# A change to a kernel

A Trainium2 kernel in raw Bass. Each change is traced through the code before it is run; then its result is given, and at the end why.

## The inputs

The reference program's inputs, by name, type and shape:

~~~text
x: float32 [4, 512, 512]
ctx_2048: float32 [4, 512, 512]
L0_ffn_Wr: float32 [512, 8]
L0_ffn_Wg: float32 [8, 512, 512]
L0_ffn_Wu: float32 [8, 512, 512]
L0_ffn_Wd: float32 [8, 512, 512]
~~~

## The kernel

This version passes the check below. Parts that the changes do not touch are left out, as marked.

~~~python
from contextlib import ExitStack
import concourse.bass as bass
from concourse import mybir
F32 = mybir.dt.float32
F32R = mybir.dt.float32r
BF16 = mybir.dt.bfloat16
I32 = mybir.dt.int32
U32 = mybir.dt.uint32
ALU = mybir.AluOpType
ACT = mybir.ActivationFunctionType
AX_X = mybir.AxisListType.X
ds = bass.ds
P = 128
B, S, D = 4, 512, 512
E, F, TOPK = 8, 512, 2
KC = D // P
# ... lines 17 to 34 stand in the diff
    def __init__(self, eng, sem, per, i, before=0):
        self.eng, self.sem, self.per, self.start, self.n = eng, sem, per, before + i * per, 0
    def add(self, ins):
        ins.then_inc(self.sem, 1)
        self.n += 1
    def sync(self):
        self.eng.wait_ge(self.sem, self.start + self.n)
    def sync_alone(self, wait_alone):
        wait_alone(self.eng, self.sem, self.start + self.n)
    def link(self, ins):
        self.add(ins)
        self.sync()
    def close(self):
        assert self.n == self.per, (self.n, self.per)
def xattn_moe(nc, x, ctx_in, Wr, Wg, Wu, Wd, out):
    with ExitStack() as ctx:
        def sb(name, shape, dt):
            return ctx.enter_context(nc.sbuf_tensor(name, shape, dt))
        def sem(name):
            return ctx.enter_context(nc.semaphore(name))
        x1 = sb("x1", [P, NT, DW], F32)
# ... lines 56 to 64 left out
        wraw = sb("wraw", [P, 2, KC, F], F32)
        cxq = sb("cxq", [P, 2 * TB, D], F32)
        x1T = sb("x1T", [P, 2, KC, P], F32)
        rows = sb("rows", [P, DW], F32)
        rown = sb("rown", [P, D], F32)
        hid = sb("hid", [P, D], F32)
        sg = sb("sg", [P, D], F32)
        yt = sb("yt", [P, D], F32)
        rT = sb("rT", [P, 2, KC, P], F32R)
        hT = sb("hT", [P, 2, KC, P], F32R)
        zero = sb("zero", [P, DW], F32)
        wr = sb("wr", [P, KC, E], F32)
# ... lines 77 to 82 stand in the diff
        alti = sb("alti", [P, E], I32)
        io = sb("io", [P, 64], F32)
        alt = sb("alt", [P, E], F32)
# ... lines 86 to 92 stand in the diff
        eps = sb("eps", [P, 1], F32)
        table_pull = sb("table_pull", [P, 1], F32)
        stats = sb("stats", [P, 2, NT, 6], F32)
        mv = sb("mv", [P, 2, NT, 2], F32)
        sd = sb("sd", [P, 2, NT], F32)
        rstd = sb("rstd", [P, NT], F32)
        nmr = sb("nmr", [P, NT], F32)
# ... lines 100 to 110 left out
        selb = sb("selb", [P, NT, E], BF16)
        place = sb("place", [P, TB, E], F32)
        picked = sb("picked", [P, 2, TB, E], F32)
        slot_i = sb("slot_i", [P, 2, NT], I32)
# ... lines 115 to 123 stand in the diff
        small = sb("small", [P, 6, NT], F32)
        ctxq = (cxq[:, 0:TB, :], ctx_odd)
# ... lines 126 to 139 stand in the diff
        ps_cmax, ps_spread, ps_wr = ps_at[0], ps_at[1], ps[7]
        def part(b, half):
            return (TB * b, TB) if b + 1 < B else (TB * b + HB * half, HB)
        def parts_before(b, half):
            return b + half
        def part_bank(b, half):
            return ps[7] if b + 1 < B else ps[2] if half else ps[0]
        def logits_of(b, half):
            return part_bank(b, half)[:, 0:part(b, half)[1] * E]
        def ranks_of(b, half):
# ... lines 150 to 156 stand in the diff
        x_loaded = [[sem(f"x_loaded{b}{h}") for h in range(2)] for b in range(B)]
# ... lines 158 to 164 stand in the diff
        ctx_rounded, x_rounded = sem("ctx_rounded"), sem("x_rounded")
        x_scaled, x_quant, xq_ready = sem("x_scaled"), sem("x_quant"), sem("xq_ready")
        ln1_var, ln1_sd, ln1_ready, ln1_done = sem("ln1_var"), sem("ln1_sd"), sem("ln1_ready"), sem("ln1_done")
        cT_formed, cT_ready = sem("cT_formed"), sem("cT_ready")
        xT_formed, xT_ready = sem("xT_formed"), sem("xT_ready")
        attn_done, x1_ready, x1_stats = sem("attn_done"), sem("x1_ready"), sem("x1_stats")
# ... lines 171 to 173 left out
        chosen, ranks_done, slots_ready = sem("chosen"), sem("ranks_done"), sem("slots_ready")
        scattered = [sem("scattered_even"), sem("scattered_odd")]
# ... lines 176 to 178 left out
        table_ready = sem("table_ready")
        padded, rows_loaded, rows_ready = sem("padded"), sem("rows_loaded"), sem("rows_ready")
        rT_formed, rT_high, rT_low = sem("rT_formed"), sem("rT_high"), sem("rT_low")
# ... lines 182 to 197 stand in the diff
        def table_value(eng, column, low, high=NTILE):
            return eng.value_load(tab[0:1, column:column + 1], min_val=low, max_val=high)
        def pad_expert(eng, e):
            pad = eng.value_load(tab[0:1, T_PAD + e:T_PAD + e + 1], min_val=0, max_val=ZROW - P)
            eng.dma_start(grouped[ds(pad, P), :], zero[:, :]).then_inc(padded, 16)
        block = ctx.enter_context(nc.Block())
        @block.sync
        def _(sp):
# ... lines 206 to 217 left out
            sp.dma_start(wr[:, :, :], Wr.rearrange("(k p) e -> p k e", p=P)).then_inc(wr_loaded, 16)
# ... lines 219 to 222 left out
            for b in range(2, B):
                for h in range(2):
                    load_x(b, h)
# ... lines 226 to 236 stand in the diff
            sp.wait_ge(padded, 16 * (E + 1))
            sp.wait_ge(table_ready, 1)
            sp.wait_ge(scattered[0], 16 * NT)
            sp.wait_ge(scattered[1], 16 * NT)
            def load_rows(t):
                row = sp.value_load(tab[0:1, ds(T_ROW + t, 1)], min_val=0, max_val=ZROW)
                sp.dma_start(rows[:, :], grouped[ds(row, P), :]).then_inc(rows_loaded, 16)
            def store_result(t):
# ... lines 245 to 257 stand in the diff
            with sp.Fori(1, NFULL - 1) as t:
                rows_and_result(t)
            with sp.Fori(NFULL - 1, NTILE - 1) as t:
                with sp.If(t + 1 < tiles_):
# ... lines 262 to 272 stand in the diff
            nc.gpsimd.memset(before[:, :], 1.0).then_inc(pool_set, 1)
            nc.gpsimd.memset(ones[:, :], 1.0).then_inc(pool_set, 1)
# ... lines 275 to 284 stand in the diff
                                    base=0, pattern=[[1, P]], channel_multiplier=-1).then_inc(masks_ready, 1)
            nc.gpsimd.affine_select(out=lead[:, :, :], in_=lead[:, :, :], compare_op=ALU.is_gt, fill=0.0,
                                    base=0, pattern=[[1, E], [-1, E]], channel_multiplier=0).then_inc(masks_ready, 1)
            def load_weights(e, m, stage):
                src = weights[m][ds(e, 1)].rearrange("a (k p) f -> p (a k) f", p=P)
                pool.dma_start(wraw[:, stage, :, :], src).then_inc(w_loaded[stage], 16)
            def split_weights(e, m, slot_, stage, nth):
                wait_alone(pool, w_loaded[stage], 16 * (nth + 1))
                high, low = wsplit[:, slot_, m, 0, :, :], wsplit[:, slot_, m, 1, :, :]
                nc.gpsimd.tensor_scalar(high, wraw[:, stage, :, :], 1.0, 1.0, ALU.mult, ALU.mult).then_inc(w_split, 1)
                pool.wait_ge(w_split, 4 * e + (1, 3, 4)[m])
                nc.gpsimd.tensor_tensor(low, wraw[:, stage, :, :], high.bitcast(F32),
                                        ALU.subtract).then_inc((w_split, w_first_two, w_ready)[m], 1)
# ... lines 298 to 300 left out
                    wait_alone(pool, w_first_two, e + 1)
                else:
                    wait_alone(pool, w_ready, e + 1)
# ... lines 304 to 309 stand in the diff
                        nc.gpsimd.indirect_dma_start(
                            grouped[:, :], bass.IndirectOffsetOnAxis(ap=slot_i[:, c, t:t + 1], axis=0),
                            x1[:, t, :], None).then_inc(scattered[t % 2], 16)
            pool.wait_ge(x_loaded[1][1], 16)
# ... lines 314 to 323 stand in the diff
            scatter(2, 0)
            scatter(3, 0)
            scatter(3, 1)
# ... lines 327 to 333 stand in the diff
            load_weights(2, 0, 1)
            split_weights(1, 2, 1, 0, 2)
            load_weights(2, 1, 0)
            def expert(e, slot_, nth0, nth1, first_stage, load_next):
                free = pool.value_load(tab[0:1, ds(T_FREE + e - 2, 1)], min_val=1, max_val=NTILE + 1)
# ... lines 339 to 347 left out
                if load_next:
                    load_weights(e + 1, 1, a)
# ... lines 350 to 370 stand in the diff
                nc.scalar.activation(sd[:, which, first:first + n], mv[:, which, first:first + n, 1], ACT.Sqrt,
                                     bias=eps[:, :]).then_inc(done, 1)
# ... lines 373 to 375 left out
            def ln1(b, j):
# ... lines 377 to 380 left out
                nc.scalar.activation(xn[:, b % 2, j, :], x1[:, t, 0:D], ACT.Identity, bias=nmr[:, t:t + 1],
                                     scale=rstd[:, t:t + 1]).then_inc(ln1_done, 1)
            def ln2_deviation(b, half):
                act.wait_ge(ln2_var, 2 * b + half + 1)
                deviation(1, TB * b + HB * half, HB, ln2_sd)
            def scale_blocks(buf, h, factors, done):
# ... lines 387 to 390 left out
                last.then_inc(done, 1)
            def magnitude(buf, mag, h, done):
                nc.scalar.activation(mag[:, HB * h:HB * h + HB, :], buf[:, HB * h:HB * h + HB, :], ACT.Abs,
                                     scale=MAG_SCALE).then_inc(done, 1)
# ... lines 395 to 403 left out
            def dequantise_x(b, h):
                act.wait_ge(x_rounded, 2 * b + h + 1)
                scale_blocks(xn[:, b % 2, :, :], h, xsc[:, b % 2, :], xq_ready)
            def turned_ctx(b, k):
                act.wait_ge(cT_formed, KC * b + k + 1)
                if b >= 2 and k == 0:
                    act.wait_ge(attn_done, TB * (b - 1))
# ... lines 411 to 414 left out
            def turned_x(b, j):
                act.wait_ge(xT_formed, TB * b + j + 1)
                if b >= 1:
                    act.wait_ge(attn_done, TB * (b - 1) + j + 1)
                nc.scalar.activation(xT[:, j, :, :], ps_xT[:, :].rearrange("p (k c) -> p k c", c=P),
                                     ACT.Copy).then_inc(xT_ready, 1)
            def turned_x1(b, j):
# ... lines 422 to 425 left out
                nc.scalar.activation(x1T[:, j % 2, :, :], ps_x1T[j % 2][:, :].rearrange("p (k c) -> p k c", c=P),
                                     ACT.Copy).then_inc(x1T_ready, 1)
            act.wait_ge(consts_ready, 1)
# ... lines 429 to 533 left out
            ln2_deviation(3, 1)
            turned_x1(3, 3)
# ... lines 536 to 545 stand in the diff
                                     ACT.Copy).then_inc(rT_high, 1)
            def silu(t):
                act.wait_ge(up_done, 2 * t + 1)
                nc.scalar.activation(sg[:, :], ps_g[:, :], ACT.Silu).then_inc(silu_done, 1)
            def high_hid(t):
                act.wait_ge(hT_formed, t + 1)
                nc.scalar.activation(hT[:, 0, :, :], ps_hT[:, :].rearrange("p (k c) -> p k c", c=P),
                                     ACT.Copy).then_inc(hT_high, 1)
            def result(t, first=False):
# ... lines 555 to 579 stand in the diff
            with act.Fori(2, NFULL) as t:
                tile(t)
            with act.Fori(NFULL, NTILE) as t:
                with act.If(t < tiles_):
                    tile(t)
            result(table_value(act, T_LAST + 1, NFULL - 1, NTILE - 1))
# ... lines 586 to 600 stand in the diff
            dve.wait_ge(dve_const, 8)
            def experts(ap, n=TB):
                return ap.unsqueeze(1).broadcast_to([P, n, E])
            def blocks(buf, h):
                return buf[:, HB * h:HB * h + HB, :].rearrange("p t (k c) -> p (t k) c", c=P)
# ... lines 606 to 609 left out
            def centre_router():
                dve.wait_ge(wr_summed, 1)
                V.tensor_tensor(wr[:, :, :], wr[:, :, :], ps_wr[:, 0:E].unsqueeze(1).broadcast_to([P, KC, E]),
                                ALU.subtract).then_inc(wr_centred, 1)
# ... lines 614 to 619 left out
            def ctx_maximum(b):
# ... lines 621 to 623 left out
                V.tensor_scalar(cdiag[:, b % 2, :], ident[0:NB, 0:NB], top, None, ALU.mult).then_inc(cmax_diag, 1)
            def ctx_scales(b):
# ... lines 626 to 628 left out
                V.reciprocal(cinv[:, b % 2, :], csc[:, b % 2, :]).then_inc(ctx_scaled, 1)
            def quantise_ctx(b, h):
                dve.wait_ge(ctx_scaled, b + 1)
                V.tensor_tensor(blocks(ctxq[b % 2], h), blocks(ctxq[b % 2], h), spread(cinv[:, b % 2, :], h),
                                ALU.mult).then_inc(ctx_quant, 1)
            def to_grid(c, buf, mag, h, rounded):
                v, m = buf[:, HB * h:HB * h + HB, :], mag[:, HB * h:HB * h + HB, :]
                c.link(V.scalar_tensor_tensor(v, m, MAG_FLOOR, v, ALU.max, ALU.add))
                V.scalar_tensor_tensor(v, m, MAG_FLOOR, v, ALU.max, ALU.subtract).then_inc(rounded, 1)
# ... lines 638 to 643 left out
            def dequantise_x(b, h):
                dve.wait_ge(x_rounded, 2 * b + h + 1)
                V.tensor_tensor(blocks(xn[:, b % 2, :, :], h), blocks(xn[:, b % 2, :, :], h), spread(xsc[:, b % 2, :], h),
                                ALU.mult).then_inc(xq_ready, 1)
# ... lines 648 to 651 left out
            def x_scales(b):
# ... lines 653 to 655 left out
                V.reciprocal(xinv[:, b % 2, :], xsc[:, b % 2, :]).then_inc(x_scaled, 1)
            def ln1_stats(b, h):
                dve.wait_ge(x_loaded[b][h], 16)
                for t in range(TB * b + HB * h, TB * b + HB * h + HB):
                    V.bn_stats(stats[:, 0, t, :], x1[:, t, 0:D]).then_inc(in_stats, 1)
# ... lines 661 to 668 left out
            def ln1_scale(b):
# ... lines 670 to 672 left out
                V.scalar_tensor_tensor(nmr[:, w], mv[:, 0, w, 0], -1.0, rstd[:, w], ALU.mult, ALU.mult).then_inc(ln1_ready, 1)
            def add_attention(b, j):
                t = TB * b + j
                dve.wait_ge(attn_done, t + 1)
                V.tensor_tensor(x1[:, t, 0:D], ps_at[j % 2][:, :], x1[:, t, 0:D], ALU.add).then_inc(x1_ready, 1)
            def x1_stats_of(b, j):
                t = TB * b + j
                dve.wait_ge(x1_ready, t + 1)
                V.bn_stats(stats[:, 1, t, :], x1[:, t, 0:D]).then_inc(x1_stats, 1)
# ... lines 682 to 685 left out
            def ln2_scale(b, half):
                w = slice(TB * b + HB * half, TB * b + HB * half + HB)
                dve.wait_ge(ln2_sd, 2 * b + half + 1)
                Chain(dve, in_ln2, 1, 2 * b + half).link(V.reciprocal(x1[:, w, C_RSTD], sd[:, 1, w]))
                V.scalar_tensor_tensor(x1[:, w, C_NMR], mv[:, 1, w, 0], -1.0, x1[:, w, C_RSTD],
                                       ALU.mult, ALU.mult).then_inc(ln2_ready, 1)
            def choose(b, half):
                first, n = part(b, half)
# ... lines 694 to 696 left out
                dve.wait_ge(logits_done, first + n)
# ... lines 698 to 703 left out
                V.tensor_scalar(selb[:, w, :], rank[:, 0:n, :], float(TOPK), None, ALU.is_lt).then_inc(chosen, 1)
                r.add(V.tensor_tensor(oh_all[:, :, w, :], rank[:, 0:n, :].unsqueeze(1).broadcast_to([P, 2, n, E]),
                                      io[:, 0:2].unsqueeze(2).unsqueeze(3).broadcast_to([P, 2, n, E]), ALU.is_equal))
                r.close()
            def give_slots(b, half):
                first, n = part(b, half)
# ... lines 710 to 715 stand in the diff
                r.link(V.tensor_tensor(picked[:, :, 0:n, :], oh_all[:, :, w, :],
                                       place[:, 0:n, :].unsqueeze(1).broadcast_to([P, 2, n, E]), ALU.mult))
                r.link(V.tensor_reduce(slot_f[:, :, w], picked[:, :, 0:n, :], AX_X, ALU.add))
                V.tensor_copy(slot_i[:, :, w], slot_f[:, :, w]).then_inc(slots_ready, 1)
                r.close()
# ... lines 721 to 837 left out
            n_tiles, upto, base = (count[:, i, :] for i in range(3))
            t = Chain(dve, dve_t, 15, 0)
            dve.wait_ge(counts_done, 1)
            V.tensor_tensor(tab[:, T_PAD:T_PAD + E], ps_count[:, 0:E], cape[:, :], ALU.add).then_inc(pads_ready, 1)
            t.link(V.tensor_tensor(over, ps_count[:, 0:E].unsqueeze(2).broadcast_to([P, E, NT]),
                                   rowstep[:, 0:NT].unsqueeze(1).broadcast_to([P, E, NT]), ALU.is_gt))
            t.link(V.tensor_reduce(n_tiles, over, AX_X, ALU.add))
            t.link(V.tensor_tensor(below, upto_mask[:, :, :], n_tiles.unsqueeze(1).broadcast_to([P, E, E]), ALU.mult))
            t.link(V.tensor_reduce(upto, below, AX_X, ALU.add))
# ... lines 847 to 895 stand in the diff
                V.tensor_tensor(rT[:, 1, :, :], ps_rT[:, :].rearrange("p (k c) -> p k c", c=P),
                                rT[:, 0, :, :].bitcast(F32), ALU.subtract).then_inc(rT_low, 1)
            def gate(t):
                dve.wait_ge(up_done, 2 * t + 2)
                dve.wait_ge(silu_done, t + 1)
                V.tensor_tensor(hid[:, :], ps_u[:, :], sg[:, :], ALU.mult).then_inc(hid_ready, 1)
            def low_hid(t):
                dve.wait_ge(hT_high, t + 1)
# ... lines 904 to 910 stand in the diff
            def tile(t):
                gate(t)
                low_rows(t + 1)
                low_hid(t)
            tiles_ = table_value(dve, T_TILES, NFULL)
            with dve.Fori(1, NFULL) as t:
                tile(t)
# ... lines 918 to 937 stand in the diff
                pe.wait_ge(wr_loaded, 16)
                for k in range(KC):
# ... lines 940 to 971 left out
            def attention(b, j):
                if j == 0:
                    pe.wait_ge(cT_ready, KC * (b + 1))
                    pe.wait_ge(cmax_diag, min(b + 2, B))
                if j == 1:
                    pe.wait_ge(ctx_scaled, min(b + 2, B))
# ... lines 978 to 983 left out
                last.then_inc(attn_done, 1)
# ... lines 985 to 992 left out
            def logits(b, j):
                t = TB * b + j
                half = int(b + 1 == B and j >= HB)
                first, n = part(b, half)
# ... lines 997 to 1001 left out
                if j == 0 and b == B - 1:
                    pe.wait_ge(cT_ready, KC * B)
                if half and t == first:
                    pe.wait_ge(xT_ready, NT)
# ... lines 1006 to 1009 left out
            def ranks(b, half):
                first, n = part(b, half)
                to = ranks_of(b, half)
                pe.wait_ge(chosen, parts_before(b, half) + 1)
# ... lines 1014 to 1019 left out
                for t in range(first):
                    last = nc.tensor.matmul(to.rearrange("p (t e) -> p t e", e=E), ones[:, :],
                                            selb[:, t, :].unsqueeze(1).broadcast_to([P, n, E]),
                                            start=False, stop=(t == first - 1))
                last.then_inc(ranks_done, 1)
            def counts():
                for t in range(NT):
# ... lines 1027 to 1033 stand in the diff
            turn_ctx(0, 0)
            turn_ctx(0, 1)
            turn_maxima(1)
# ... lines 1037 to 1125 left out
            def turn_rows(t):
                pe.wait_ge(rows_ready, t + 1)
# ... lines 1128 to 1145 left out
            def down(t, first=False):
                slot_ = expert_of(t)
                pe.wait_ge(hT_low, t + 1)
                if not first:
                    pe.wait_ge(yt_ready, t)
# ... lines 1151 to 1181 left out
            tiles_ = table_value(pe, T_TILES, NFULL)
# ... lines 1183 to 1207 left out
~~~

## The check

Each version is built for the chip and then run in the instruction-level simulator with its race detector on. The run must end, and the outputs must be finite and agree with the reference within bounds. A version can fail by a data race, a semaphore race, a deadlock, NaN or inf, wrong values, a read of memory that it has not written, or a refusal by the build. The simulator fills memory that was never written with NaN and refuses most reads of bytes that still belong to an earlier tile. The race detector takes semaphore waits and drains, with what follows from them, as order. Queue order serves between TensorE's matmuls and transposes, except in the row-tile case below; on another engine it does not order a compute instruction's write after an earlier compute instruction's read, whatever the distance. It also counts as data races, when nothing orders them, two engines on one PSUM bank and 32-partition quadrant, reads included; two matmuls from different row tiles of one tiling mode into one bank and quadrant; and two Pool instructions in which different Q7 cores both read or both write the same 16 partitions, the cores being counted from each operand's start partition. A wait on an engine's compute instruction covers its earlier compute instructions. Most reads of SBUF or PSUM bytes last written under another tensor's name are refused, padding included.

## Change 1, to the kernel above

~~~diff
--- before.py
+++ after.py
@@ -17,18 +17,23 @@
 TB = S // P
 NT = B * TB
 HB = TB // 2
-DW = D + 8
+DW = D + 16
 C_RSTD, C_NMR = D, D + 1
+C_TOKEN, C_TARGET = D + 2, D + 3
+C_LEAN = D + 8
+NO_TOKEN = 1 << 20
 LN_EPS = 1e-5
 FP8_MAX, ACT_EPS, W_EPS = 448.0, 1e-4, 1e-6
 CAP = B * S + P
 ZROW = E * CAP
 NTILE = (TOPK * B * S + E * (P - 1)) // P
 NFULL = TOPK * B * S // P
-NCLEAR = NFULL - 2
+NENTRY = NTILE + 1
 WARM_UP = 24
-FLIGHT = 8
-T_PAR, T_WREADY, T_ROW, T_PAD, T_FREE, T_LAST, T_LOW, T_TILES, T_END = 0, 40, 80, 120, 128, 136, 138, 139, 140
+LATE = 5
+ZRESULT = NTILE * P
+FAR = 2.0 ** 20
+T_PAR, T_WREADY, T_ROW, T_PAD, T_FREE, T_LAST, T_TILES, T_WAVE, T_LATE, T_END = 0, 40, 80, 120, 128, 136, 138, 139, 142, 147
 MAG_SCALE, MAG_FLOOR = 2.0 ** 20, 1.5 * 2.0 ** 14
 MIN_GAP = 1.2e-38
 class Chain:
@@ -77,6 +82,8 @@
         ident = sb("ident", [P, P], F32)
         before = sb("before", [P, P], BF16)
         ones = sb("ones", [P, P], BF16)
+        token = sb("token", [P, NT], I32)
+        no_token = sb("no_token", [P, 1], I32)
         ones_f = sb("ones_f", [TB * KC, P], F32)
         mean_f = sb("mean_f", [P, P], F32)
         iot = sb("iot", [P, 64], I32)
@@ -86,7 +93,7 @@
         rev = sb("rev", [P, E], F32)
         cape = sb("cape", [P, E], F32)
         lead = sb("lead", [P, E, E], F32)
-        rowstep = sb("rowstep", [P, NTILE], F32)
+        rowstep = sb("rowstep", [P, NENTRY], F32)
         upto_mask = sb("upto_mask", [P, E, E], F32)
         skip = sb("skip", [P, E], F32)
         capf = sb("capf", [P, E], F32)
@@ -115,9 +122,19 @@
         slot_f = sb("slot_f", [P, 2, NT], F32)
         oh_all = sb("oh_all", [P, 2, NT, E], F32)
         lg_all = sb("lg_all", [P, NT, E], F32)
-        m_all = sb("m_all", [P, NT], F32)
-        yrow_i = sb("yrow_i", [P, NT, 2], I32)
-        wmix = sb("wmix", [P, 2, NT], F32)
+        wave_i = sb("wave_i", [P, 3, NT], I32)
+        wave_f = sb("wave_f", [P, 3, NT], F32)
+        past = sb("past", [P, 3, NT], F32)
+        limit = sb("limit", [P, 3], F32)
+        limit_row = sb("limit_row", [P, 3], F32)
+        spill = sb("spill", [P, 2], F32)
+        late_f = sb("late_f", [P, 3, LATE], F32)
+        late_token = sb("late_token", [P, LATE, 2], F32)
+        half_pair = sb("half_pair", [P, TB, E], F32)
+        pair_mean = sb("pair_mean", [P, TB], F32)
+        row_lean = sb("row_lean", [P, NENTRY], F32)
+        row_weight = sb("row_weight", [P, NENTRY], F32)
+        half = sb("half", [P, 1], F32)
         count = sb("count", [P, 4, E], F32)
         tabf = sb("tabf", [P, T_END], F32)
         tab = sb("tab", [P, T_END], I32)
@@ -126,14 +143,12 @@
         mags = cxq[:, TB:2 * TB, :].rearrange("p t d -> p (t d)").bitcast(BF16)
         magc = mags[:, 0:TB * D].rearrange("p (t d) -> p t d", d=D)
         magx = mags[:, TB * D:2 * TB * D].rearrange("p (t d) -> p t d", d=D)
-        fetch_buf = (wraw[:, :, :, :].rearrange("p s k f -> p (s k) f"), cxq)
+        late_rows = cxq
         spare = cxq[:, 0:TB, :].rearrange("p t d -> p (t d)")
-        le = spare[:, 0:NTILE * E].rearrange("p (t e) -> p t e", e=E)
-        le2 = spare[:, 512:512 + NTILE * E].rearrange("p (t e) -> p t e", e=E)
+        le = spare[:, 0:NENTRY * E].rearrange("p (t e) -> p t e", e=E)
+        le2 = spare[:, 512:512 + NENTRY * E].rearrange("p (t e) -> p t e", e=E)
         below = spare[:, 512:512 + E * E].rearrange("p (e f) -> p e f", f=E)
         over = spare[:, 1024:1024 + E * NT].rearrange("p (e j) -> p e j", j=NT)
-        expo = spare[:, 1152:1152 + NT * E].rearrange("p (t e) -> p t e", e=E)
-        expo2 = spare[:, 1280:1280 + NT * E].rearrange("p (t e) -> p t e", e=E)
         ohm = spare[:, 1408:1408 + 2 * NT * E].rearrange("p (a e) -> p a e", e=E)
         ps = [ctx.enter_context(nc.psum_tensor(f"ps{i}", [P, 512], F32)) for i in range(8)]
         ps_cT, ps_xT, ps_at, ps_x1T, ps_count = ps[0:2], ps[2], ps[4:6], (ps[3], ps[6]), ps[6]
@@ -150,7 +165,7 @@
             return part_bank(b, half)[:, TB * E:(TB + part(b, half)[1]) * E]
         ps_g, ps_u, ps_y, ps_hT, ps_rT = ps[0], ps[1], ps[4], ps[5], ps[2]
         grouped = nc.dram_tensor("grouped", [ZROW + P, DW], F32, kind="Internal").ap()
-        results = nc.dram_tensor("results", [NTILE * P, D], F32, kind="Internal").ap()
+        results = nc.dram_tensor("results", [NTILE * P + P, D], F32, kind="Internal").ap()
         x_rows = x.rearrange("b s d -> (b s) d")
         out_rows = out.rearrange("b s d -> (b s) d")
         weights = (Wg, Wu, Wd)
@@ -158,7 +173,7 @@
         ctx_loaded = [[sem(f"ctx_loaded{b}{h}") for h in range(2)] for b in range(B)]
         wr_loaded = sem("wr_loaded")
         masks_ready, consts_ready, pool_set = sem("masks_ready"), sem("consts_ready"), sem("pool_set")
-        dve_const = sem("dve_const")
+        dve_const, zero_ready, tokens_set = sem("dve_const"), sem("zero_ready"), sem("tokens_set")
         ctx_maxed, cmax_turned, cmax_diag = sem("ctx_maxed"), sem("cmax_turned"), sem("cmax_diag")
         cmax_spread, ctx_scaled, ctx_quant = sem("cmax_spread"), sem("ctx_scaled"), sem("ctx_quant")
         ctx_mag, x_mag = sem("ctx_mag"), sem("x_mag")
@@ -182,16 +197,22 @@
         up_done, silu_done, hid_ready = sem("up_done"), sem("silu_done"), sem("hid_ready")
         hT_formed, hT_high, hT_low = sem("hT_formed"), sem("hT_high"), sem("hT_low")
         tiles_done, yt_ready, yt_stored = sem("tiles_done"), sem("yt_ready"), sem("yt_stored")
-        exp_in, exp_done, mix_ready = sem("exp_in"), sem("exp_done"), sem("mix_ready")
-        fetched_low = sem("fetched_low")
-        fetched_high = [sem(f"fetched_high{s}") for s in range(FLIGHT)]
-        low_mixed, row_ready, out_stored = sem("low_mixed"), sem("row_ready"), sem("out_stored")
+        rows_free, row_weighed = sem("rows_free"), sem("row_weighed")
+        leaning, waves_ready = sem("leaning"), sem("waves_ready")
+        wave_added = [sem("wave1_added"), sem("wave2_added")]
+        group_added = [sem(f"group_added{g}") for g in range(B)]
+        out_stored = sem("out_stored")
+        late_known = sem("late_known")
+        late_loaded = [sem(f"late_loaded{j}") for j in range(LATE)]
+        late_based = [sem(f"late_based{j}") for j in range(LATE)]
+        last_added, late_stored = sem("last_added"), sem("late_stored")
         results_cleared = sem("results_cleared")
         waited = sem("waited")
         in_cmax, in_cscale, in_cgrid = sem("in_cmax"), sem("in_cscale"), sem("in_cgrid")
         in_xmax, in_xscale, in_xgrid = sem("in_xmax"), sem("in_xscale"), sem("in_xgrid")
         in_stats, in_aggr, in_ln1, in_aggr2, in_ln2 = sem("in_stats"), sem("in_aggr"), sem("in_ln1"), sem("in_aggr2"), sem("in_ln2")
-        in_choice, in_slots, dve_t, dve_m = sem("in_choice"), sem("in_slots"), sem("dve_t"), sem("dve_m")
+        in_choice, in_lean, in_slots = sem("in_choice"), sem("in_lean"), sem("in_slots")
+        dve_t, dve_m = sem("dve_t"), sem("dve_m")
         def wait_alone(eng, sem_, value):
             eng.wait_ge(sem_, value)
             eng.sem_inc(waited, 1)
@@ -226,11 +247,10 @@
                 sp.wait_ge(cT_formed, KC * (b - 1))
                 for h in range(2):
                     load_ctx(b, h)
-                if b == 2:
-                    sp.wait_ge(consts_ready, 1)
-                    sp.dma_start(grouped[ZROW:ZROW + P, :], zero[:, :]).then_inc(padded, 16)
-                    sp.dma_start(results[NCLEAR * P:, :].rearrange("(t p) d -> p t d", p=P),
-                                 zero[:, 0:D].unsqueeze(1).broadcast_to([P, NTILE - NCLEAR, D])).then_inc(results_cleared, 16)
+            sp.wait_ge(zero_ready, 2)
+            sp.dma_start(grouped[ZROW:ZROW + P, :], zero[:, :]).then_inc(padded, 16)
+            sp.dma_start(results.rearrange("(t p) d -> p t d", p=P),
+                         zero[:, 0:D].unsqueeze(1).broadcast_to([P, NTILE + 1, D])).then_inc(results_cleared, 16)
             sp.wait_ge(pads_ready, 1)
             for e in range(E // 2):
                 pad_expert(sp, e)
@@ -245,13 +265,13 @@
                 sp.wait_ge(yt_ready, t + 1)
                 sp.dma_start(results[ds(t * P, P), :], yt[:, :]).then_inc(yt_stored, 16)
             load_rows(0)
-            sp.wait_ge(rows_ready, 1)
+            sp.wait_ge(rows_free, 1)
             load_rows(1)
-            sp.wait_ge(rows_ready, 2)
+            sp.wait_ge(rows_free, 2)
             load_rows(2)
             sp.wait_ge(results_cleared, 16)
             def rows_and_result(t):
-                sp.wait_ge(rows_ready, t + 2)
+                sp.wait_ge(rows_free, t + 2)
                 load_rows(t + 2)
                 store_result(t - 1)
             tiles_ = table_value(sp, T_TILES, NFULL)
@@ -262,11 +282,7 @@
                     rows_and_result(t)
             store_result(table_value(sp, T_LAST, NFULL - 2, NTILE - 2))
             store_result(table_value(sp, T_LAST + 1, NFULL - 1, NTILE - 1))
-            with sp.Fori(0, NT) as i:
-                sp.wait_ge(row_ready, i + 1)
-                sp.dma_start(out_rows[ds(i * P, P), :],
-                             x1[:, ds(i, 1), 0:D].rearrange("p a d -> p (a d)")).then_inc(out_stored, 16)
-            sp.wait_ge(out_stored, 16 * NT)
+            sp.wait_ge(yt_stored, 16 * NFULL)
         @block.gpsimd
         def _(pool):
             nc.gpsimd.memset(ident[:, :], 0.0).then_inc(pool_set, 1)
@@ -275,10 +291,12 @@
             nc.gpsimd.memset(ones_f[:, :], 1.0).then_inc(pool_set, 1)
             nc.gpsimd.memset(mean_f[:, :], 1.0 / D).then_inc(pool_set, 1)
             nc.gpsimd.memset(x1[:, :, D:DW], 0.0).then_inc(pool_set, 1)
+            nc.gpsimd.iota(token[:, :], pattern=[[P, NT]], base=0, channel_multiplier=1).then_inc(pool_set, 1)
+            nc.gpsimd.iota(no_token[:, :], pattern=[[0, 1]], base=NO_TOKEN, channel_multiplier=0).then_inc(pool_set, 1)
             nc.gpsimd.memset(lead[:, :, :], -MIN_GAP).then_inc(pool_set, 1)
             nc.gpsimd.iota(iot[:, :], pattern=[[1, 64]], base=0, channel_multiplier=0).then_inc(pool_set, 1)
             nc.gpsimd.iota(alti[:, :], pattern=[[0, E // 2], [-2, 2]], base=1, channel_multiplier=0).then_inc(pool_set, 1)
-            pool.wait_ge(pool_set, 9)
+            pool.wait_ge(pool_set, 11)
             nc.gpsimd.affine_select(out=ident[:, :], in_=ident[:, :], compare_op=ALU.not_equal, fill=1.0,
                                     base=0, pattern=[[-1, P]], channel_multiplier=1).then_inc(masks_ready, 1)
             nc.gpsimd.affine_select(out=before[:, :], in_=before[:, :], compare_op=ALU.is_gt, fill=0.0,
@@ -304,6 +322,8 @@
             def scatter(b, half):
                 first, n = part(b, half)
                 pool.wait_ge(slots_ready, parts_before(b, half) + 1)
+                pool.wait_ge(leaning, parts_before(b, half) + 1)
+                pool.wait_ge(tokens_set, 2)
                 for t in range(first, first + n):
                     pool.wait_ge(ln2_ready, t // HB + 1)
                     for c in range(2):
@@ -314,10 +334,9 @@
             load_weights(0, 0, 1)
             load_weights(0, 1, 0)
             scatter(0, 0)
-            pool.wait_ge(attn_done, 2 * TB)
+            pool.wait_ge(x_rounded, 2 * B)
             split_weights(0, 0, 0, 1, 0)
             load_weights(0, 2, 1)
-            pool.wait_ge(x_rounded, 2 * B)
             split_weights(0, 1, 0, 0, 0)
             load_weights(1, 0, 0)
             scatter(1, 0)
@@ -327,7 +346,7 @@
             pool.wait_ge(table_ready, 1)
             split_weights(0, 2, 0, 1, 1)
             load_weights(1, 1, 1)
-            pool.wait_ge(mix_ready, 1)
+            pool.wait_ge(waves_ready, 1)
             split_weights(1, 0, 1, 0, 1)
             load_weights(1, 2, 0)
             split_weights(1, 1, 1, 1, 2)
@@ -350,21 +369,66 @@
             with pool.Fori(0, E // 2 - 2) as q:
                 expert(2 + 2 * q, 0, 3 + 3 * q, 3 + 3 * q, 1, True)
                 expert(3 + 2 * q, 1, 4 + 3 * q, 5 + 3 * q, 0, True)
+            def wave_of_rows(n, i, added):
+                nc.gpsimd.indirect_dma_start(
+                    x1[:, i, 0:D], None, results[:, :],
+                    bass.IndirectOffsetOnAxis(ap=wave_i[:, n, i:i + 1], axis=0), compute_op=ALU.add).then_inc(added, 16)
+            def tiles_stored(n):
+                wait_alone(pool, yt_stored, table_value(pool, T_WAVE + n, 1) * 16)
             expert(E - 2, 0, 9, 9, 1, True)
+            tiles_stored(0)
+            pool.wait_ge(scattered[0], 16 * NT)
+            pool.wait_ge(scattered[1], 16 * NT)
+            for i in range(NT):
+                wave_of_rows(0, i, wave_added[0])
             expert(E - 1, 1, 10, 11, 0, False)
-            def fetch(i, which, fetched):
+            for j in range(LATE):
+                row = pool.value_load(tab[0:1, T_LATE + j:T_LATE + j + 1], min_val=0, max_val=ZROW)
+                pool.dma_start(late_token[:, j, :], grouped[ds(row, P), C_TOKEN:C_TARGET + 1]).then_inc(late_known, 16)
+            tiles_stored(1)
+            wait_alone(pool, wave_added[0], 16 * NT)
+            for i in range(NT):
+                wave_of_rows(1, i, wave_added[1])
+            tiles_stored(2)
+            wait_alone(pool, wave_added[1], 16 * NT)
+            for i in range(NT):
+                wave_of_rows(2, i, group_added[i // TB])
+            for g in range(B):
+                pool.wait_ge(group_added[g], 16 * TB)
+                pool.dma_start(out_rows[P * TB * g:P * TB * (g + 1), :].rearrange("(t p) d -> p t d", p=P),
+                               x1[:, TB * g:TB * (g + 1), 0:D]).then_inc(out_stored, 16)
+            tiles_ = table_value(pool, T_TILES, NFULL)
+            def late_load(j):
+                wait_alone(pool, yt_stored, (tiles_ - (LATE - 1 - j)) * 16)
+                pool.dma_start(late_rows[:, j, :], results[ds((tiles_ - (LATE - j)) * P, P), :]).then_inc(late_loaded[j], 16)
+            def late_base(j, add):
                 nc.gpsimd.indirect_dma_start(
-                    fetch_buf[i // FLIGHT][:, i % FLIGHT, :], None, results[:, :],
-                    bass.IndirectOffsetOnAxis(ap=yrow_i[:, i, which:which + 1], axis=0)).then_inc(fetched, 16)
-            wait_alone(pool, yt_stored, table_value(pool, T_LOW, NFULL // 2) * 16)
-            for i in range(NT):
-                fetch(i, 0, fetched_low)
-            wait_alone(pool, yt_stored, table_value(pool, T_TILES, NFULL) * 16)
-            for i in range(NT):
-                pool.wait_ge(low_mixed, i + 1)
-                if i >= FLIGHT:
-                    pool.wait_ge(row_ready, i - FLIGHT + 1)
-                fetch(i, 1, fetched_high[i % FLIGHT])
+                    late_rows[:, j, :], None, out_rows,
+                    bass.IndirectOffsetOnAxis(ap=late_token[:, j, 0:1].bitcast(I32), axis=0),
+                    **add).then_inc(late_based[j], 16)
+            def late_store(j):
+                nc.gpsimd.indirect_dma_start(
+                    out_rows, bass.IndirectOffsetOnAxis(ap=late_token[:, j, 1:2].bitcast(I32), axis=0),
+                    late_rows[:, j, :], None, bounds_check=NT * P - 1, oob_is_err=False).then_inc(late_stored, 16)
+            for j in range(LATE - 2):
+                late_load(j)
+            wait_alone(pool, late_known, 16 * LATE)
+            wait_alone(pool, out_stored, 16 * B)
+            late_base(LATE - 1, {})
+            for j in range(LATE - 2):
+                pool.wait_ge(late_loaded[j], 16)
+                late_base(j, {"compute_op": ALU.add})
+            for j in range(LATE - 2):
+                pool.wait_ge(late_based[j], 16)
+                late_store(j)
+            late_load(LATE - 2)
+            pool.wait_ge(late_loaded[LATE - 2], 16)
+            late_base(LATE - 2, {"compute_op": ALU.add})
+            pool.wait_ge(late_based[LATE - 2], 16)
+            late_store(LATE - 2)
+            pool.wait_ge(last_added, 1)
+            late_store(LATE - 1)
+            pool.wait_ge(late_stored, 16 * LATE)
         @block.scalar
         def _(act):
             def deviation(which, first, n, done):
@@ -536,10 +600,19 @@
             act.wait_ge(pads_ready, 1)
             for e in range(E // 2, E):
                 pad_expert(act, e)
+            nc.scalar.activation(table_pull[:, :], eps[:, :], ACT.Tanh)
             def normalise_rows(t):
                 act.wait_ge(rows_loaded, 16 * (t + 1))
                 nc.scalar.activation(rown[:, :], rows[:, 0:D], ACT.Identity, bias=rows[:, C_NMR:C_NMR + 1],
                                      scale=rows[:, C_RSTD:C_RSTD + 1]).then_inc(rows_ready, 1)
+            def lean_rows(t):
+                expert_ = act.value_load(tab[0:1, ds(T_WREADY + t, 1)], min_val=1, max_val=E)
+                nc.scalar.activation(row_lean[:, ds(t, 1)], rows[:, ds(expert_ + (C_LEAN - 1), 1)], ACT.Tanh,
+                                     scale=rows[:, C_RSTD:C_RSTD + 1]).then_inc(rows_free, 1)
+            def weigh_rows(t):
+                act.wait_ge(rows_free, t + 1)
+                nc.scalar.activation(row_weight[:, ds(t, 1)], row_lean[:, ds(t, 1)], ACT.Identity, bias=half[:, :],
+                                     scale=half[:, :]).then_inc(row_weighed, 1)
             def high_rows(t):
                 act.wait_ge(rT_formed, t + 1)
                 nc.scalar.activation(rT[:, 0, :, :], ps_rT[:, :].rearrange("p (k c) -> p k c", c=P),
@@ -555,25 +628,32 @@
                 act.wait_ge(tiles_done, t + 2)
                 if not first:
                     act.wait_ge(yt_stored, 16 * t)
-                nc.scalar.activation(yt[:, :], ps_y[:, :], ACT.Copy).then_inc(yt_ready, 1)
+                act.wait_ge(row_weighed, t + 1)
+                nc.scalar.activation(yt[:, :], ps_y[:, :], ACT.Copy, scale=row_weight[:, ds(t, 1)]).then_inc(yt_ready, 1)
             normalise_rows(0)
+            lean_rows(0)
             high_rows(0)
+            weigh_rows(0)
             normalise_rows(1)
-            act.wait_ge(exp_in, 1)
-            nc.scalar.activation(expo2, expo, ACT.Exp).then_inc(exp_done, 1)
+            lean_rows(1)
             silu(0)
             high_rows(1)
+            weigh_rows(1)
             normalise_rows(2)
+            lean_rows(2)
             high_hid(0)
             silu(1)
             high_rows(2)
+            weigh_rows(2)
             result(0, True)
             high_hid(1)
             def tile(t):
                 act.wait_ge(hid_ready, t)
                 normalise_rows(t + 1)
+                lean_rows(t + 1)
                 silu(t)
                 high_rows(t + 1)
+                weigh_rows(t + 1)
                 result(t - 1)
                 high_hid(t)
             tiles_ = table_value(act, T_TILES, NFULL)
@@ -586,15 +666,20 @@
         @block.vector
         def _(dve):
             V = nc.vector
-            V.memset(zero[:, :], 0.0).then_inc(dve_const, 1)
+            V.memset(zero[:, :], 0.0).then_inc(zero_ready, 1)
+            V.memset(half[:, :], 0.5).then_inc(dve_const, 1)
             V.memset(eps[:, :], LN_EPS).then_inc(dve_const, 1)
             dve.wait_ge(masks_ready, 3)
             V.tensor_copy(io[:, :], iot[:, :]).then_inc(dve_const, 1)
             V.tensor_copy(alt[:, :], alti[:, :]).then_inc(dve_const, 1)
+            dve.wait_ge(zero_ready, 1)
+            V.tensor_copy(zero[:, C_TARGET:C_TARGET + 1], no_token[:, :].bitcast(F32)).then_inc(zero_ready, 1)
+            for c in (C_TOKEN, C_TARGET):
+                V.tensor_copy(x1[:, :, c], token[:, :].bitcast(F32)).then_inc(tokens_set, 1)
             dve.wait_ge(dve_const, 4)
             V.tensor_scalar(rev[:, :], io[:, 0:E], -1.0, float(E), ALU.mult, ALU.add).then_inc(consts_ready, 1)
             V.tensor_scalar(cape[:, :], io[:, 0:E], float(CAP), None, ALU.mult).then_inc(dve_const, 1)
-            V.tensor_scalar(rowstep[:, :], io[:, 0:NTILE], float(P), None, ALU.mult).then_inc(dve_const, 1)
+            V.tensor_scalar(rowstep[:, :], io[:, 0:NENTRY], float(P), None, ALU.mult).then_inc(dve_const, 1)
             V.tensor_scalar(capf[:, :], io[:, 0:E], 0.0, float(CAP), ALU.mult, ALU.add).then_inc(dve_const, 1)
             V.tensor_tensor(upto_mask[:, :, :], io[:, 0:E].unsqueeze(2).broadcast_to([P, E, E]),
                             io[:, 0:E].unsqueeze(1).broadcast_to([P, E, E]), ALU.is_ge).then_inc(dve_const, 1)
@@ -710,6 +795,13 @@
                 w = slice(first, first + n)
                 r = Chain(dve, in_slots, 3, parts_before(b, half))
                 dve.wait_ge(in_choice, 5 * (parts_before(b, half) + 1))
+                q = Chain(dve, in_lean, 2, parts_before(b, half))
+                dve.wait_ge(chosen, parts_before(b, half) + 1)
+                q.link(V.scalar_tensor_tensor(half_pair[:, 0:n, :], selb[:, w, :], 0.5, lg_all[:, w, :], ALU.mult, ALU.mult))
+                q.link(V.tensor_reduce(pair_mean[:, 0:n], half_pair[:, 0:n, :], AX_X, ALU.add))
+                V.tensor_tensor(x1[:, w, C_LEAN:C_LEAN + E], lg_all[:, w, :], pair_mean[:, 0:n].unsqueeze(2).broadcast_to([P, n, E]),
+                                ALU.subtract).then_inc(leaning, 1)
+                q.close()
                 dve.wait_ge(ranks_done, parts_before(b, half) + 1)
                 r.link(V.tensor_tensor(place[:, 0:n, :], ranks_of(b, half).rearrange("p (t e) -> p t e", e=E),
                                        experts(cape[:, :], n), ALU.add))
@@ -847,49 +939,53 @@
             t.add(V.tensor_scalar(tab[:, T_FREE:T_FREE + E], upto, 1.0, None, ALU.add))
             t.add(V.tensor_tensor(tab[:, T_LAST:T_LAST + 2], upto[:, E - 1:E].broadcast_to([P, 2]), rev[:, E - 2:E],
                                   ALU.subtract))
-            t.add(V.tensor_copy(tab[:, T_LOW:T_TILES + 1], upto[:, E - 2:E]))
+            t.add(V.tensor_copy(tab[:, T_TILES:T_TILES + 1], upto[:, E - 1:E]))
             t.add(V.scalar_tensor_tensor(skip[:, :], n_tiles, -float(P), capf[:, :], ALU.mult, ALU.add))
-            t.link(V.tensor_tensor(le, io[:, 0:NTILE].unsqueeze(2).broadcast_to([P, NTILE, E]), experts(upto, NTILE),
+            t.link(V.tensor_tensor(le, io[:, 0:NENTRY].unsqueeze(2).broadcast_to([P, NENTRY, E]), experts(upto, NENTRY),
                                    ALU.is_ge))
-            t.add(V.tensor_tensor(le2, le, experts(skip[:, :], NTILE), ALU.mult))
-            t.link(V.tensor_reduce(tabf[:, T_WREADY:T_WREADY + NTILE], le[:, :, 0:E - 1], AX_X, ALU.add))
-            t.add(V.tensor_reduce(tabf[:, T_ROW:T_ROW + NTILE], le2, AX_X, ALU.add))
-            t.link(V.tensor_scalar(tab[:, T_WREADY:T_WREADY + NTILE], tabf[:, T_WREADY:T_WREADY + NTILE], 1.0, None, ALU.add))
-            t.add(V.tensor_tensor(tab[:, T_ROW:T_ROW + NTILE], tabf[:, T_ROW:T_ROW + NTILE], rowstep[:, :], ALU.add))
+            t.add(V.tensor_tensor(le2, le, experts(skip[:, :], NENTRY), ALU.mult))
+            t.link(V.tensor_reduce(tabf[:, T_WREADY:T_WREADY + NENTRY], le[:, :, 0:E - 1], AX_X, ALU.add))
+            t.add(V.tensor_reduce(tabf[:, T_ROW:T_ROW + NENTRY], le2, AX_X, ALU.add))
+            t.link(V.tensor_scalar(tab[:, T_WREADY:T_WREADY + NENTRY], tabf[:, T_WREADY:T_WREADY + NENTRY], 1.0, None, ALU.add))
+            t.add(V.tensor_tensor(tab[:, T_ROW:T_ROW + NENTRY], tabf[:, T_ROW:T_ROW + NENTRY], rowstep[:, :], ALU.add))
             t.link(V.tensor_tensor(base, upto, n_tiles, ALU.subtract))
-            V.tensor_scalar(tab[:, T_PAR:T_PAR + NTILE], tab[:, T_WREADY:T_WREADY + NTILE], 1, 1,
+            V.tensor_scalar(tab[:, T_PAR:T_PAR + NENTRY], tab[:, T_WREADY:T_WREADY + NENTRY], 1, 1,
                             ALU.bitwise_and, ALU.bitwise_xor).then_inc(table_ready, 1)
             t.close()
-            def mix_weights():
-                m = Chain(dve, dve_m, 24, 0)
+            def waves():
+                m = Chain(dve, dve_m, 26, 0)
+                m.add(V.tensor_scalar(spill[:, 0:1], n_tiles[:, E - 1:E], -float(LATE), 0.0, ALU.add, ALU.max))
+                m.add(V.tensor_scalar(spill[:, 1:2], n_tiles[:, E - 1:E], float(LATE), None, ALU.is_gt))
+                m.add(V.tensor_scalar(late_f[:, 0, :], io[:, 0:LATE], n_tiles[:, E - 1:E], -float(LATE), ALU.add, ALU.add))
                 m.link(V.scalar_tensor_tensor(base, base, float(P), cape[:, :], ALU.mult, ALU.subtract))
-                m.link(V.tensor_tensor(ohm, oh_all[:, :, :, :].rearrange("p a t e -> p (a t) e"), experts(base, 2 * NT), ALU.mult))
+                m.add(V.scalar_tensor_tensor(limit[:, 0:2], n_tiles[:, E - 3:E - 1], spill[:, 1:2], upto[:, E - 4:E - 2],
+                                             ALU.mult, ALU.add))
+                m.add(V.tensor_tensor(limit[:, 2:3], upto[:, E - 2:E - 1], spill[:, 0:1], ALU.add))
+                m.add(V.tensor_scalar(late_f[:, 1, :], late_f[:, 0, :], float(P), 0.0, ALU.mult, ALU.max))
+                m.add(V.tensor_scalar(late_f[:, 2, :], late_f[:, 0, :], 0.0, float(CAP), ALU.is_lt, ALU.mult))
+                m.link(V.tensor_tensor(ohm, oh_all[:, :, :, :].rearrange("p a t e -> p (a t) e"), experts(base, 2 * NT),
+                                       ALU.mult))
+                m.add(V.tensor_scalar(tab[:, T_WAVE:T_WAVE + 3], limit[:, :], 1.0, None, ALU.max))
+                m.add(V.tensor_scalar(limit_row[:, :], limit[:, :], float(P), None, ALU.mult))
+                m.add(V.scalar_tensor_tensor(tab[:, T_LATE:T_LATE + LATE], late_f[:, 1, :], float((E - 1) * CAP),
+                                             late_f[:, 2, :], ALU.add, ALU.add))
                 m.link(V.tensor_reduce(small[:, 0:2, :].rearrange("p a t -> p (a t)"), ohm, AX_X, ALU.add))
                 m.link(V.tensor_tensor(slot_f[:, :, :], slot_f[:, :, :], small[:, 0:2, :], ALU.add))
-                first_low = small[:, 4, :]
-                m.add(V.tensor_tensor(first_low, slot_f[:, 0, :], slot_f[:, 1, :], ALU.is_lt))
-                m.add(V.tensor_tensor(small[:, 0, :], slot_f[:, 0, :], slot_f[:, 1, :], ALU.min))
-                m.link(V.tensor_tensor(small[:, 1, :], slot_f[:, 0, :], slot_f[:, 1, :], ALU.max))
-                m.link(V.tensor_copy(yrow_i[:, :, :], small[:, 0:2, :].rearrange("p a t -> p t a")))
-                m.link(V.tensor_reduce(m_all[:, :], lg_all[:, :, :], AX_X, ALU.max))
-                m.link(V.tensor_tensor(expo, lg_all[:, :, :], m_all[:, :].unsqueeze(2).broadcast_to([P, NT, E]), ALU.subtract))
-                V.tensor_tensor(expo, expo, x1[:, :, C_RSTD:C_RSTD + 1].broadcast_to([P, NT, E]), ALU.mult).then_inc(exp_in, 1)
-                dve.wait_ge(exp_done, 1)
-                m.link(V.tensor_reduce(small[:, 2, :], expo2, AX_X, ALU.add))
-                m.link(V.reciprocal(small[:, 2, :], small[:, 2, :]))
-                m.link(V.tensor_tensor(expo2, expo2, small[:, 2, :].unsqueeze(2).broadcast_to([P, NT, E]), ALU.mult))
-                for n in range(2):
-                    m.link(V.tensor_tensor(expo, expo2, oh_all[:, n, :, :], ALU.mult))
-                    m.link(V.tensor_reduce(wmix[:, n, :], expo, AX_X, ALU.add))
-                m.link(V.tensor_tensor(small[:, 3, :], wmix[:, 0, :], wmix[:, 1, :], ALU.add))
-                m.link(V.reciprocal(small[:, 3, :], small[:, 3, :]))
-                m.link(V.tensor_tensor(wmix[:, :, :], wmix[:, :, :], small[:, 3, :].unsqueeze(1).broadcast_to([P, 2, NT]),
-                                       ALU.mult))
-                m.link(V.tensor_scalar(small[:, 5, :], first_low, -1.0, 1.0, ALU.mult, ALU.add))
-                m.link(V.tensor_tensor(small[:, 0:2, :], wmix[:, :, :], small[:, 4:6, :], ALU.mult))
-                m.link(V.tensor_tensor(small[:, 2:4, :], wmix[:, :, :], small[:, 0:2, :], ALU.subtract))
-                m.link(V.tensor_tensor(wmix[:, 0, :], small[:, 0, :], small[:, 1, :], ALU.add))
-                V.tensor_tensor(wmix[:, 1, :], small[:, 2, :], small[:, 3, :], ALU.add).then_inc(mix_ready, 1)
+                first, second = wave_f[:, 0, :], small[:, 1, :]
+                m.add(V.tensor_tensor(second, slot_f[:, 0, :], slot_f[:, 1, :], ALU.max))
+                m.link(V.tensor_tensor(first, slot_f[:, 0, :], slot_f[:, 1, :], ALU.min))
+                m.link(V.tensor_scalar(small[:, 2, :], first, limit_row[:, 0:1], FAR, ALU.is_lt, ALU.mult))
+                m.link(V.tensor_tensor(small[:, 2, :], small[:, 2, :], first, ALU.add))
+                m.add(V.tensor_tensor(small[:, 3, :], small[:, 2, :], second, ALU.max))
+                m.link(V.tensor_tensor(wave_f[:, 1, :], small[:, 2, :], second, ALU.min))
+                m.add(V.tensor_scalar(small[:, 4, :], wave_f[:, 1, :], limit_row[:, 1:2], None, ALU.is_lt))
+                m.link(V.tensor_tensor(small[:, 3, :], small[:, 3, :], wave_f[:, 1, :], ALU.subtract))
+                m.link(V.tensor_tensor(small[:, 3, :], small[:, 3, :], small[:, 4, :], ALU.mult))
+                m.link(V.tensor_tensor(wave_f[:, 2, :], wave_f[:, 1, :], small[:, 3, :], ALU.add))
+                m.link(V.tensor_tensor(past[:, :, :], wave_f[:, :, :], limit_row[:, :].unsqueeze(2).broadcast_to([P, 3, NT]),
+                                       ALU.is_ge))
+                m.link(V.scalar_tensor_tensor(wave_f[:, :, :], past[:, :, :], FAR, wave_f[:, :, :], ALU.mult, ALU.add))
+                V.tensor_scalar(wave_i[:, :, :], wave_f[:, :, :], float(ZRESULT), None, ALU.min).then_inc(waves_ready, 1)
                 m.close()
             def low_rows(t):
                 dve.wait_ge(rT_high, t + 1)
@@ -904,7 +1000,7 @@
                 V.tensor_tensor(hT[:, 1, :, :], ps_hT[:, :].rearrange("p (k c) -> p k c", c=P),
                                 hT[:, 0, :, :].bitcast(F32), ALU.subtract).then_inc(hT_low, 1)
             low_rows(0)
-            mix_weights()
+            waves()
             gate(0)
             low_rows(1)
             low_hid(0)
@@ -918,20 +1014,9 @@
             with dve.Fori(NFULL, NTILE) as t:
                 with dve.If(t < tiles_):
                     tile(t)
-            def mix(buf, i, s, which, done):
-                xi = x1[:, ds(i, 1), 0:D].rearrange("p a d -> p (a d)")
-                V.scalar_tensor_tensor(xi, buf[:, ds(s, 1), :].rearrange("p a d -> p (a d)"), wmix[:, which, ds(i, 1)],
-                                       xi, ALU.mult, ALU.add).then_inc(done, 1)
-            dve.wait_ge(mix_ready, 1)
-            dve.wait_ge(fetched_low, 16 * NT)
-            with dve.Fori(0, FLIGHT) as s:
-                mix(fetch_buf[0], s, s, 0, low_mixed)
-            for i in range(NT):
-                dve.wait_ge(low_mixed, min(FLIGHT + i, NT))
-                dve.wait_ge(fetched_high[i % FLIGHT], 16 * (i // FLIGHT + 1))
-                mix(fetch_buf[i // FLIGHT], i, i % FLIGHT, 1, row_ready)
-                if i + FLIGHT < NT:
-                    mix(fetch_buf[1], i + FLIGHT, i, 0, low_mixed)
+            dve.wait_ge(late_based[LATE - 1], 16)
+            dve.wait_ge(yt_ready, table_value(dve, T_TILES, NFULL))
+            V.tensor_tensor(late_rows[:, LATE - 1, :], late_rows[:, LATE - 1, :], yt[:, :], ALU.add).then_inc(last_added, 1)
         @block.tensor
         def _(pe):
             def sum_router():
@@ -1027,7 +1112,7 @@
                     last = nc.tensor.matmul(ps_count[:, 0:E], ones[:, :], selb[:, t, :], start=(t == 0), stop=(t == NT - 1))
                 return last
             pe.wait_ge(masks_ready, 2)
-            pe.wait_ge(pool_set, 9)
+            pe.wait_ge(pool_set, 11)
             turn_maxima(0)
             spread_maxima(0)
             sum_router()
~~~

### Trace

**1. Hunks in order.**
- Constants: `DW` becomes 528, `NENTRY` 40, `ZRESULT` 4992; the `tab` layout is new.
- SBUF: `token`, `no_token`, the wave, late and row-weight tiles arrive; `wmix`, `yrow_i` and `m_all` go. `late_rows = cxq`, and `le`/`le2` grow to 40 entries. `results` gains 128 rows.
- Semaphores: `zero_ready`, `tokens_set`, `leaning`, `rows_free`, `row_weighed`, and the wave and late sets; the `exp_*`, `mix_ready` and `fetched_*` sets go.
- SP: one clear of all `results`; row reloads wait on `rows_free`; the output loop is gone.
- Pool: two iotas; scatter waits on more; `x_rounded` replaces an `attn_done` wait; three accumulating gathers, then the late rows.
- ACT: `lean_rows`, `weigh_rows`, and `yt` scaled by a column.
- DVE: constants, token columns, lean columns, `waves()`, one final add.
- PE: `pool_set` 11.

**2. Set-up order.** The old nine `pool_set` increments plus two iotas make 11, matching both printed waits. DVE waits `masks_ready` 3, issued after Pool's wait on 11, so the token copies follow the memset of `x1[:, :, D:DW]`. The increments before the wait on `dve_const` 4 are `half`, `eps`, `io`, `alt`; four more reach 8. `zero` is memset, DVE waits `zero_ready` 1, writes `C_TARGET`, and SP waits for 2. ACT's pads wait on `pads_ready`, a later DVE increment. ACT's reads of `half` are covered by `consts_ready`, whose instruction follows `dve_const` 4.

**3. Table.** NTILE = 5112 // 128 = 39. `T_PAR` 0..39, `T_WREADY` 40..79, `T_ROW` 80..119 hold 40 entries exactly. `T_TILES` is 138, `T_WAVE` 139..141, `T_LATE` 142..146, end 147. `le` takes 320 floats of `spare`, `le2` 512..831, `over` 1024..1151, `ohm` 1408..1663, so these four do not overlap. The chain still has 15 members, since the `T_LOW` copy became a `T_TILES` copy.

**4. Lean columns.** `q` has two links and `close()` wants 2; start is 2·i. Can the next part's reduce overwrite `pair_mean` while the previous subtract reads it? That subtract is followed by `r.link` waits on later DVE instructions, and a wait covers earlier ones. Scatter waits `leaning` and `tokens_set` 2 before reading whole rows. The value is (la − lb)/2; Tanh with the row's rstd, then 0.5·x + 0.5, is the two-way softmax.

**5. Row path on ACT.** `lean_rows(t)` reads column expert + 519, from 520 to 527, inside 528. For t = tiles, the seven `le` terms give 8, in range, and `T_ROW` gives ZROW, a cleared row. `rows_free` sits on the second reader of `rows`, so SP's reload follows both reads. `tab` is safe: SP waits `table_ready` before the load whose completion ACT waits on. `weigh_rows` waits `rows_free`, and `result` waits `row_weighed` t + 1. A `[P,1]` scale pointer on an ACTIVATE is an allowed operand. Tanh beside Silu costs at most table loads.

**6. `waves()` count.** Members: three, base 4, limits 5 and 6, late 7 and 8, `ohm` 9, `T_WAVE` 10, `limit_row` 11, `T_LATE` 12, reduce 13, `slot_f` 14, `second` 15, `first` 16, then 17 to 26 at the last `wave_f`. The declared 26 agrees. Each link covers the adds before it: `spill` before `limit`, `late_f` before `T_LATE`, `small[:, 3]` before its subtract.

**7. Wave values.** With n7 ≤ 5 the limits are upto[4], upto[5], upto[6]; experts 6 and 7: first goes in wave 2, second late. Experts 2 and 5: wave 0, then wave 2, because second is past upto[5] and `wave_f[2]` keeps it. With n7 = 6 the limits are upto[5], upto[6], upto[6]+1: experts 6 and 7 give wave 1, then wave 2 or late. Already-taken entries become FAR and clamp to row 4992, which SP cleared. All results are counted once.

**8. Gather order.** `tiles_stored(0)` waits on SP stores, which follow SP's waits on `results_cleared`, `padded` and `scattered`. Pool also waits for both `scattered` semaphores at 256 (8 tiles × 2 × 16) before accumulating into `x1`. The next wave waits the full 256. In the last wave each group semaphore collects 64. The Trainium skill's DMA page warns that an accumulate beside another access of the same bytes loses writes; these full waits keep them apart.

**9. Can `tiles_stored(0)` deadlock ahead of `expert(E - 1)`?** It needs at most tiles through expert 5. ACT writes tile u to `yt`, for SP to store, during tile u + 1, which belongs to expert 6 if that is not empty; its weights are split already. Expert 7's own wait needs the same tiles. Some middle lines of `expert` and PE's tile are left out; the printed waits do not cycle.

**10. Late rows.** `late_load(j)` takes tile tiles − 5 + j after tiles − 4 + j stores: right. Only one `yt` store is in flight, so a count cannot be met early. `late_f` negative gives 7·CAP + CAP = ZROW, whose target 2^20 exceeds 2047 and is skipped. `cxq` is free: `waves_ready` follows DVE's last scratch use. DVE's add waits `late_based[4]` and all of `yt_ready`; nothing rewrites `yt` afterwards.

**11. Do late reads of `out` cross late stores?** Real tokens in expert 7's tiles are distinct. Padding lanes carry token 0. `late_base(4)` is issued first and not waited on before `late_store(0)`, `(1)` or `(2)`: its padding lanes read `out` row 0. If token 0 chose expert 7 and its tile is among those three, no wait on `late_based[4]` itself stands between that read and a write of row 0. The value is then discarded. This depends on the routing; token 0 picks expert 7 in about a quarter of cases. Dummy tiles with low j are waited on before the first real store.

**12. Moved Pool wait.** `attn_done` 8 before `split_weights(0, 0, ...)` becomes `x_rounded` 8. Whether `wsplit` shares storage that attention reads is in left-out lines, so this stays unsettled. Pool makes nothing after this wait that x quantising needs, so no cycle.

**13. End.** SP waits only 512 on `yt_stored`; the last store may outlive that wait, but it writes an internal tensor, and the output is covered by `late_stored` 80. The space total cannot be formed; growth is about 2 KiB.

**14. Forecast.** No certain fault was found. The riskiest new access is the accumulate into `x1`, closed by `wait_alone(pool, wave_added[0], 16 * NT)` and its pair. The chief doubt is the row-0 read of step 11, a data race, if at all, only for some routings, then the moved wait of step 12. A pass is the likelier result.

Verdict before the run: it passes the check (chance of passing: 69 in 100).

### Result

The version failed with a semaphore race.

~~~text
SemaphoreRace: The program ends on core 0 but no engine of the core is ordered after these semaphore increments. Wait for each on core 0 before the program ends (a plain Pool drain also waits for Pool's own DMAs):
  semaphore $182 yt_stored: SP (I-312) (incremented it to 576)
~~~

## Why change 1 failed

Another version passed the same check. Against the failing version:

~~~diff
--- before.py
+++ after.py
@@ -33,7 +33,7 @@
 LATE = 5
 ZRESULT = NTILE * P
 FAR = 2.0 ** 20
-T_PAR, T_WREADY, T_ROW, T_PAD, T_FREE, T_LAST, T_TILES, T_WAVE, T_LATE, T_END = 0, 40, 80, 120, 128, 136, 138, 139, 142, 147
+T_PAR, T_WREADY, T_ROW, T_PAD, T_FREE, T_LAST, T_TILES, T_WAVE, T_LATE, T_STORED, T_END = 0, 40, 80, 120, 128, 136, 138, 139, 142, 147, 152
 MAG_SCALE, MAG_FLOOR = 2.0 ** 20, 1.5 * 2.0 ** 14
 MIN_GAP = 1.2e-38
 class Chain:
@@ -282,7 +282,7 @@
                     rows_and_result(t)
             store_result(table_value(sp, T_LAST, NFULL - 2, NTILE - 2))
             store_result(table_value(sp, T_LAST + 1, NFULL - 1, NTILE - 1))
-            sp.wait_ge(yt_stored, 16 * NFULL)
+            wait_alone(sp, yt_stored, tiles_ * 16)
         @block.gpsimd
         def _(pool):
             nc.gpsimd.memset(ident[:, :], 0.0).then_inc(pool_set, 1)
@@ -397,10 +397,10 @@
                 pool.wait_ge(group_added[g], 16 * TB)
                 pool.dma_start(out_rows[P * TB * g:P * TB * (g + 1), :].rearrange("(t p) d -> p t d", p=P),
                                x1[:, TB * g:TB * (g + 1), 0:D]).then_inc(out_stored, 16)
-            tiles_ = table_value(pool, T_TILES, NFULL)
             def late_load(j):
-                wait_alone(pool, yt_stored, (tiles_ - (LATE - 1 - j)) * 16)
-                pool.dma_start(late_rows[:, j, :], results[ds((tiles_ - (LATE - j)) * P, P), :]).then_inc(late_loaded[j], 16)
+                stored = table_value(pool, T_STORED + j, NFULL - LATE + 1 + j, NTILE - LATE + 1 + j)
+                wait_alone(pool, yt_stored, stored * 16)
+                pool.dma_start(late_rows[:, j, :], results[ds(stored * P - P, P), :]).then_inc(late_loaded[j], 16)
             def late_base(j, add):
                 nc.gpsimd.indirect_dma_start(
                     late_rows[:, j, :], None, out_rows,
@@ -953,10 +953,12 @@
                             ALU.bitwise_and, ALU.bitwise_xor).then_inc(table_ready, 1)
             t.close()
             def waves():
-                m = Chain(dve, dve_m, 26, 0)
+                m = Chain(dve, dve_m, 27, 0)
                 m.add(V.tensor_scalar(spill[:, 0:1], n_tiles[:, E - 1:E], -float(LATE), 0.0, ALU.add, ALU.max))
                 m.add(V.tensor_scalar(spill[:, 1:2], n_tiles[:, E - 1:E], float(LATE), None, ALU.is_gt))
                 m.add(V.tensor_scalar(late_f[:, 0, :], io[:, 0:LATE], n_tiles[:, E - 1:E], -float(LATE), ALU.add, ALU.add))
+                m.add(V.tensor_scalar(tab[:, T_STORED:T_STORED + LATE], io[:, 0:LATE], upto[:, E - 1:E], 1.0 - LATE,
+                                      ALU.add, ALU.add))
                 m.link(V.scalar_tensor_tensor(base, base, float(P), cape[:, :], ALU.mult, ALU.subtract))
                 m.add(V.scalar_tensor_tensor(limit[:, 0:2], n_tiles[:, E - 3:E - 1], spill[:, 1:2], upto[:, E - 4:E - 2],
                                              ALU.mult, ALU.add))
~~~

The message names the increment of `yt_stored` to 576, which is the 36th store at 16 each. SP ends on `sp.wait_ge(yt_stored, 16 * NFULL)`, with NFULL = 32, so it waits for 512. The tile count is only known at run time.

Pool's highest wait is `late_load(LATE - 2)`: `(tiles_ - (LATE - 1 - j)) * 16` with j = 3, that is (tiles − 1) × 16. The message lists 576 as the only unobserved increment, so the count was 36 and that wait is 560. The last tile is never loaded, because DVE adds it straight from `yt`, waiting on `yt_ready`. ACT waits on `yt_stored` only before overwriting `yt`. So nothing observes 576, and only that increment is listed.

The passing kernel's Pool waited `table_value(pool, T_TILES, NFULL) * 16` before its high fetches; the change removed that.

The rule comes from the message: some engine must be ordered after every DMA's increment before the end. The repair `wait_alone(sp, yt_stored, tiles_ * 16)` restores a real wait, so it cures the fault. Pool's `T_STORED` values equal the old ones and do not bear on it.

Chip: unclear, not run. The store writes only the last tile's rows of `results`, which nothing reads in this run. The Trainium skill's DMA page wants a semaphore at 0 at first DMA use, which a late increment could spoil.

The trace in hindsight. Step 13 held the fault and let it go: "SP waits only 512 on `yt_stored`; the last store may outlive that wait, but it writes an internal tensor". It assumed that only the data matters, and judged the end of the program by `late_stored`. Step 10 had already counted Pool's waits; its j = 3 stops at tiles − 1, and no `late_load(LATE - 1)` is printed. Asking who waits for tiles × 16 would have shown nobody, while the removed Pool wait did.

Step 7 also errs. For experts 2 and 5 with n7 ≤ 5, second lies below upto[5], so it is taken in wave 1; `wave_f[2]` then becomes FAR and clamps. Its conclusion that rows count once still holds there.

Step 11's row-0 doubt stands in lines the passing version keeps; that check reported nothing on it, and other routings are not run.

To carry over. When a change drops a consumer's wait on a DMA semaphore whose final value depends on run-time data, find an engine that still waits for that full value before the end, even if the bytes are never read again.
